# A change to a kernel

A Trainium2 kernel in raw Bass. Each change is traced through the code before it is run; then its result is given, and at the end why.

## The inputs

From the reference program:

~~~python
kernel_name = 'mk_seq_postln_d2_jaxref_r4_781a82'
~~~

The reference program's inputs, by name, type and shape:

~~~text
L0_attn_x: float32 [8, 512, 256]
L0_attn_in_proj_w: float32 [1024, 256]
L0_attn_conv_w: float32 [512, 1, 4]
L0_attn_conv_b: float32 [512]
L0_attn_x_proj_w: float32 [257, 512]
L0_attn_dt_proj_w: float32 [512, 1]
L0_attn_dt_proj_b: float32 [512]
L0_attn_A_log: float32 [1, 128]
L0_attn_norm_w: float32 [512]
L0_attn_out_proj_w: float32 [256, 512]
L0_ffn_w1_w: float32 [1024, 256]
L0_ffn_w1_s: float32 [1024]
L0_ffn_w2_w: float32 [1024, 256]
L0_ffn_w2_s: float32 [1024]
L0_ffn_h1_w: float32 [1024, 1024]
L0_ffn_h1_s: float32 [1024]
L0_ffn_h2_w: float32 [1024, 1024]
L0_ffn_h2_s: float32 [1024]
L0_ffn_w3_w: float32 [256, 1024]
L0_ffn_w3_s: float32 [256]
L1_attn_w_qkv: float32 [768, 256]
L1_attn_w_swiglu: float32 [512, 256]
L1_attn_w_out: float32 [256, 256]
L1_ffn_gate_w: float32 [256, 8]
L1_ffn_fc_w: float32 [8, 256, 1024]
L1_ffn_proj_w: float32 [8, 1024, 256]
~~~

## The kernel

This version passes the check below. Parts that the changes do not touch are left out, as marked.

~~~python
from contextlib import ExitStack
import concourse.bass as bass
from concourse import mybir
import numpy as np
F32 = mybir.dt.float32
BF16 = mybir.dt.bfloat16
U32 = mybir.dt.uint32
ALU = mybir.AluOpType
ACT = mybir.ActivationFunctionType
AX = mybir.AxisListType.X
P = 128
BATCH, SEQ, DIM = 8, 512, 256
INNER = 512
# ... lines 14 to 16 left out
EXPERTS = 8
TT = SEQ // P
# ... lines 19 to 23 left out
BLK = 32
# ... lines 25 to 30 left out
NORMS = 3
TILES = BATCH * TT
JOB = 256
# ... lines 34 to 39 stand in the diff
FIRST = 1
def hold(eng, passed):
    eng.sem_inc(passed, 1)
BY_DVE = (0, 1)
BY_PE = (2, 3)
def project_phase(nc, bank, d, used):
    with ExitStack() as ctx:
        def sb(name, shape, dt=F32):
            return ctx.enter_context(nc.sbuf_tensor(name, shape, dt))
# ... lines 49 to 52 left out
        def sem(name):
            counts.append(dma_sem(name))
            return counts[-1]
# ... lines 56 to 77 left out
        w_in = dma_sem("p_w_in")
        x_in = [dma_sem(f"p_x_in{q}") for q in range(2)]
# ... lines 80 to 110 left out
        def _(sp):
            for q in counts:
                sp.sem_inc(q, FIRST)
            for dst, src in ((wx, "wxT"), (cw, "conv_w"), (cb, "conv_b"), (ident, "ident"), (wbc, "wbcT"),
                             (dtw, "dt_w"), (dtb, "dt_b")):
                sp.dma_start(dst[:], d[src]).then_inc(wx_in if src == "wxT" else w_in, 16)
            def part_of(c, s):
                for key, cols in (("V_SEQ", slice(V_COL, B_COL)), ("B_SEQ", slice(B_COL, DT_COL)),
                                  ("DTD_SEQ", slice(DT_COL, CUT))):
                    sp.dma_start(d[key][c, s], part[:, s % 2, c, :, cols]).then_inc(part_out[s % 2], 16)
# ... lines 121 to 147 left out
        def _(pool):
            for s in range(BATCH):
                if s > 1:
                    pool.wait_ge(xi_ps, FIRST + (s - 1) * KI)
                pool.dma_start(xT[:, s % 2], d["xT"][s]).then_inc(x_in[s % 2], 16)
# ... lines 153 to 282 left out
        def _(dve):
# ... lines 284 to 329 left out
            def steps(s):
# ... lines 331 to 336 left out
                dve.scalar_tensor_tensor(out=val[:, s % 2, :, DT_COL:], in0=pre[:], scalar=0.0, in1=lnw[:],
                                         op0=ALU.max, op1=ALU.add).then_inc(val_ok, 1)
# ... lines 339 to 361 left out
LANES = 4
HALVES = BATCH // LANES
PAIR = 2
GROUPS = BATCH // PAIR
CHUNK = 64
CHUNKS = SEQ // CHUNK
HALF_STEPS = HALVES * CHUNK
SLOTS = GROUPS * CHUNK
STEPS = 4
ROW_BLOCKS = CHUNK // STEPS
YBLK = 16
RUNS = BATCH * (CHUNK + 1)
YBLKS = CHUNK // YBLK
DIAG = 8
RING = 4
BUFS = 2
# ... lines 378 to 408 left out
ORDER = sorted(USED_AT, key=lambda p: USED_AT[p])
# ... lines 410 to 418 left out
LATE = ("qk", "v", "swi", "wout")
# ... lines 420 to 423 left out
FULL = tuple(sorted(UNITS, key=lambda u: FIRST_USE[u]))
SHORT = tuple(n for n in FULL if n not in LATE)
TAIL = ("wz", "qk", "wo", "v", "w1a", "w2a", "w1b", "w2b", "swi", "wout", *(f"h1{j}" for j in range(KH)),
# ... lines 427 to 449 left out
QK_SQ_AT = {7: (0,), 8: (1,), 9: (2,), 10: (3,)}
QK_UNIT_AT = {12: ((0, 1), (1, 1)), 13: ((2, 1), (3, 1)), 14: ((0, 0), (1, 0)), 15: ((2, 0), (3, 0))}
# ... lines 452 to 457 stand in the diff
    at, per = slots.index(n), count // len(slots)
    return range(at * per, (at + 1) * per)
def freed_by(product, i):
    if product == "swi":
        return ("sg_free", KD, i) if i < KD else ("hh_ok", KD, i - KD)
    return (*FREED_BY[product], i)
def place(m, name):
    if isinstance(m, int) and m == 0:
        at = SHORT.index(name)
        return at % WRING, at // WRING + 1
    if isinstance(m, int) and m == CHUNKS:
        at = LATE.index(name)
    elif isinstance(m, int) and m == CHUNKS - 1:
        at = TAIL.index(name)
    else:
        at = FULL.index(name)
    return at % WRING, len(SHORT) // WRING + (m - 1) * (len(FULL) // WRING) + at // WRING + 1
def stream_phase(nc, bank, d, used):
    with ExitStack() as ctx:
        def sb(name, shape, dt=F32):
            return ctx.enter_context(nc.sbuf_tensor(name, shape, dt))
        def sem(name):
            used.append(nc.alloc_semaphore(name))
            return used[-1]
# ... lines 482 to 521 left out
        tiles = (lambda a: a.rearrange("p (b g t) -> p b g t", b=TT, g=BATCH))
        tiles_by_batch = (lambda a: a.rearrange("p (b g t) -> p g b t", b=TT, g=BATCH))
        w_in = sem("s_w_in")
# ... lines 525 to 528 left out
        in_v = [[sem(f"s_in_v{r}{f}") for f in range(HALVES)] for r in range(BUFS)]
        in_b = [[sem(f"s_in_b{r}{f}") for f in range(HALVES)] for r in range(BUFS)]
# ... lines 531 to 535 left out
        pool_kept = sem("s_pool_kept")
        dve_kept = sem("s_dve_kept")
        h_ok = sem("s_h_ok")
        diag_ok = sem("s_diag_ok")
        read_ok = sem("s_read_ok")
        y_cp = sem("s_y_cp")
        filled = sem("s_filled")
        pe_passed = sem("s_pe_passed")
        sp_passed = sem("s_sp_passed")
        in_w = [sem(f"m_in_w{r}") for r in range(WRING)]
        k_in = sem("m_k_in")
        set_ok = sem("m_set_ok")
        const_ok = sem("m_const_ok")
# ... lines 549 to 551 left out
        DMA_SEMS = "xT_in x_in out_dma".split()
# ... lines 553 to 558 left out
        def S(name, m=""):
# ... lines 560 to 563 left out
        def _(sp):
            def row_block(j, buf, lanes):
                if 0 in lanes:
                    sp.wait_ge(x_ps, (j + 1) * (GROUPS * STEPS))
                    hold(sp, sp_passed)
                    sp.wait_ge(e_ps, (j + 1) * (HALVES * STEPS))
# ... lines 570 to 573 left out
                for s in lanes:
                    q, hf = 32 * (s % LANES), s // LANES
                    sp.dma_start(vrow[q:q + PAIRS, buf, hf], d["V_STEPS"][s, :, j].partition_broadcast(PARTS)).then_inc(in_v[buf][hf], 16)
                    sp.dma_start(brow[q:q + PAIRS, buf, hf], d["B_STEPS"][s, :, j].unsqueeze(1).broadcast_to([PARTS, PARTS, STEPS * STATE])).then_inc(in_b[buf][hf], 16)
            def dt_rows(k, slot):
                sp.wait_ge(pool_kept, 2 * k + 2)
                hold(sp, sp_passed)
                sp.dma_start(decay[:, slot].rearrange("p l d -> p (l d)"), d["DTP_HALF"][k].partition_broadcast(P)
                             ).then_inc(in_dt[slot], 16)
# ... lines 583 to 607 left out
            def weights(m, name, before):
# ... lines 609 to 611 left out
                slot, _ = place(m, name)
                src = d["w3s"][("w3a", "w3b").index(name)] if name in ("w3a", "w3b") else d["units"][UNITS.index(name)]
                sp.dma_start(w[:, slot], src).then_inc(in_w[slot], 16)
# ... lines 615 to 619 left out
            def chunk_x(m):
# ... lines 621 to 623 left out
                sp.dma_start(xa[:], d["x_chunk"][m]).then_inc(S("x_in"), 16)
# ... lines 625 to 645 left out
            def body(c, m, last):
                for k in range(HALF_STEPS):
                    if not (last and k + RING >= HALF_STEPS):
                        dt_rows(c * HALF_STEPS + k + RING, k % RING)
                    j, r = (k - 2) // (HALVES * STEPS) + 1, (k - 2) % (HALVES * STEPS)
                    if k >= 2 and r < 4 and not (last and j == ROW_BLOCKS):
# ... lines 652 to 659 stand in the diff
                    if m is None and k == 24:
                        sp.wait_ge(w3_out, 32)
                        for i in range(WRING):
                            weights(0, SHORT[i], None)
# ... lines 664 to 672 left out
            sp.dma_start(unit[:], d["unit"]).then_inc(w_in, 16)
            sp.dma_start(a_log[:], d["A_log"]).then_inc(w_in, 16)
# ... lines 675 to 688 left out
            for c in range(2, CHUNKS - 1):
                body(c, c - 1, False)
            body(CHUNKS - 1, CHUNKS - 2, True)
            end = CHUNKS - 1
# ... lines 693 to 695 left out
                    store(end - 1)
                    stored(end - 1)
            for i in range(WRING):
# ... lines 699 to 705 stand in the diff
            pe.sem_inc(x_ps, X_CREDIT)
            pe.sem_inc(e_ps, E_CREDIT)
            pe.wait_ge(w_in, 32)
            def x_outer(c, n):
                t, g = n // GROUPS, n % GROUPS
                buf, hf, at = t // STEPS % BUFS, g // 2, t % STEPS
                if at == 0 and g % 2 == 0:
                    pe.wait_ge(in_v[buf][hf], (c * (ROW_BLOCKS // BUFS) + t // (STEPS * BUFS) + 1) * LANE_IN)
                    hold(pe, pe_passed)
                    pe.wait_ge(in_b[buf][hf], (c * (ROW_BLOCKS // BUFS) + t // (STEPS * BUFS) + 1) * LANE_IN)
# ... lines 716 to 723 left out
            def e_rows(c, k):
                t, hf = k // HALVES, k % HALVES
                buf = t // STEPS % BUFS
                if t % STEPS == 0 and hf == 0:
                    pe.wait_ge(in_e[buf], (c * (ROW_BLOCKS // BUFS) + t // (STEPS * BUFS) + 1) * HALVES * 16)
# ... lines 729 to 732 left out
            def contract(c, k):
# ... lines 734 to 738 left out
                at = t % YBLK
# ... lines 740 to 744 left out
            def loaded(m, name):
                slot, count = place(m, name)
                pe.wait_ge(in_w[slot], 16 * count)
            def bank_read(m, product, i, attn):
                at = ORDER.index((product, i)) - 1
                while not attn and ORDER[at][0] in OF_ATTENTION:
                    at -= 1
                before, j = ORDER[at]
# ... lines 753 to 757 left out
            def z(m, i, tail):
                if i == 0:
                    loaded(m, "wz")
                    pe.wait_ge(S("xT_in"), 16 * (m + 1))
                    if tail:
                        pe.wait_ge(h_ok, GROUPS + CHUNKS * SLOTS)
                        pe.wait_ge(S("x2_ok"), FIRST + m * 2)
                slot, _ = place(m, "wz")
# ... lines 766 to 776 left out
            def project(m, pair, i, tail):
# ... lines 778 to 780 left out
                slot, _ = place(m, "wo")
# ... lines 782 to 794 left out
            def gate(m, j, tail):
# ... lines 796 to 803 left out
                slot, _ = place(m, "w1a" if j < 4 else "w1b")
# ... lines 805 to 809 left out
            def up(m, j, tail):
                if j % 4 == 0:
                    loaded(m, "w2a" if j < 4 else "w2b")
                slot, _ = place(m, "w2a" if j < 4 else "w2b")
# ... lines 814 to 818 left out
            def hidden_1(m, j, ks, tail):
# ... lines 820 to 825 left out
                slot, _ = place(m, f"h1{j}")
# ... lines 827 to 831 left out
            def hidden_2(m, j, ks, tail):
# ... lines 833 to 838 left out
                slot, _ = place(m, f"h2{j}")
# ... lines 840 to 844 left out
            def mlp_out(m, pair, i, ks, tail):
# ... lines 846 to 850 left out
                for k in ks:
                    slot, _ = place(m, "w3a" if k < 4 else "w3b")
# ... lines 853 to 867 left out
            def q_and_k(m, i, tail):
# ... lines 869 to 873 left out
                slot, _ = place(m + 1, "qk")
# ... lines 875 to 892 left out
            def values(m, c, tail):
# ... lines 894 to 897 left out
                slot, _ = place(m + 1, "v")
# ... lines 899 to 903 left out
            def swiglu(m, i, tail):
# ... lines 905 to 911 left out
                slot, _ = place(m + 1, "swi")
# ... lines 913 to 918 left out
            def attended(m, pair, tail):
# ... lines 920 to 922 left out
                slot, _ = place(m + 1, "wout")
# ... lines 924 to 930 left out
            def mix(m, n, attn):
# ... lines 932 to 981 left out
                for pair in range(2):
                    if n == W3_AT[pair][0]:
                        bank_read(m, "w3", pair, attn)
                    if n in W3_AT[pair]:
                        at = W3_AT[pair].index(n)
# ... lines 987 to 1058 left out
        def _(act):
# ... lines 1060 to 1067 left out
            def diagonals(c, group):
                act.wait_ge(c_in, 16 * (c + 1))
                for hf in range(HALVES):
                    at = group % 2 * DIAG * (BLK + 1) + hf * YBLK
# ... lines 1072 to 1259 left out
            def body(c, m, last):
                attn = m is not None and not (isinstance(m, int) and m == 0)
                for k in range(HALF_STEPS):
# ... lines 1263 to 1271 left out
                    if k % (HALVES * DIAG) == 4:
                        group = k // (HALVES * DIAG) + 1
# ... lines 1274 to 1387 left out
        def _(dve):
# ... lines 1389 to 1407 left out
            def add(c, n):
# ... lines 1409 to 1436 left out
            def flat(t, pair):
# ... lines 1438 to 1611 left out
LEAD = 4
XS = 4
def expert_phase(nc, bank, d, out):
    with ExitStack() as ctx:
        def sb(name, shape, dt=F32):
            return ctx.enter_context(nc.sbuf_tensor(name, shape, dt))
# ... lines 1618 to 1624 stand in the diff
        fc = sb("e_fc", [P, 2, KD * HID])
        pj = sb("e_pj", [P, 2, KH * DIM])
        xs = sb("e_xs", [P, XS, JT, DIM])
        cT = sb("e_cT", [P, 2, KD, SEQ])
        hid = sb("e_hid", [P, 2, KH, JOB])
        made = sb("e_made", [P, 2, JT, DIM])
        top = sb("e_top", [P, 2, TILES, EXPERTS])
        ex = sb("e_ex", [P, TILES, EXPERTS])
        at = sb("e_at", [P, TILES, EXPERTS], U32)
        atf = sb("e_atf", [P, TILES, EXPERTS])
# ... lines 1635 to 1641 stand in the diff
        slotf = sb("e_slotf", [P, 2, TILES])
        slot = sb("e_slot", [P, 2, TILES], U32)
        whose = sb("e_whose", [P, JOBS])
        rows = sb("e_rows", [P, JOBS], U32)
        st = sb("e_st", [P, TILES, 6])
        mv = sb("e_mv", [P, TILES, 2])
        rstd = sb("e_rstd", [P, TILES])
        eps = sb("e_eps", [P, 1])
        w_in = sem("e_w_in")
# ... lines 1651 to 1659 stand in the diff
        xs_in = [sem(f"e_xs_in{k}") for k in range(XS)]
        fc_in = [sem(f"e_fc_in{k}") for k in range(2)]
        pj_in = [sem(f"e_pj_in{k}") for k in range(2)]
        T_ps, T_a, T_v = sem("e_T_ps"), sem("e_T_a"), sem("e_T_v")
        up_ps, up_ok, down_ps, made_ok = sem("e_up_ps"), sem("e_up_ok"), sem("e_down_ps"), sem("e_made_ok")
        made_out, made_free, sp_passed = sem("e_made_out"), sem("e_made_free"), sem("e_sp_passed")
        got_in = [sem(f"e_got_in{s}") for s in range(BATCH)]
        sum1, sum2, st_ok, mv_ok, ln_l, ln_ok, y_ok = (sem("e_" + n) for n in ("sum1", "sum2", "st_ok", "mv_ok", "ln_l",
                                                                              "ln_ok", "y_ok"))
        out_dma = sem("e_out_dma")
        NW = len(names)
        T0, D0 = 6, 4
        block = ctx.enter_context(nc.Block())
        @block.sync
        def _(sp):
            for k in names:
                sp.dma_start(w[k][:], d[k]).then_inc(w_in, 16)
            for s in range(BATCH):
# ... lines 1678 to 1686 stand in the diff
                sp.wait_ge(made_out, 16 * (j + 1))
# ... lines 1688 to 1697 stand in the diff
            for s in range(BATCH):
                sp.wait_ge(y_ok, (s + 1) * TT)
                sp.dma_start(out[s], got[:, 0, s * TT:(s + 1) * TT]).then_inc(out_dma, 16)
            sp.wait_ge(out_dma, 16 * BATCH)
        @block.gpsimd
        def _(pool):
            pool.memset(eps[:], LN_EPS).then_inc(eps_ok, 1)
            def fetch(j):
                if j >= 2:
                    pool.wait_ge(up_ps, LEAD + (j - 1) * (KH // 2))
                pool.indirect_dma_start(fc[:, j % 2], None, d["FC_ROWS"],
                                        bass.IndirectOffsetOnAxis(ap=rows[:, j:j + 1], axis=0)).then_inc(fc_in[j % 2], 16)
                if j >= 2:
# ... lines 1711 to 1728 stand in the diff
                    pool.indirect_dma_start(got[:, k, c], None, d["EXPERT_OUT"],
                                            bass.IndirectOffsetOnAxis(ap=slot[:, k, c:c + 1], axis=0)
                                            ).then_inc(got_in[c // TT], 16)
        @block.tensor
        def _(pe):
            for q in (T_ps, up_ps, down_ps):
                pe.sem_inc(q, LEAD)
            def product(dst, lhs, rhs, n):
                for k in range(n):
                    mm = pe.matmul(dst, lhs(k), rhs(k), start=(k == 0), stop=(k == n - 1))
                return mm
# ... lines 1740 to 1752 stand in the diff
                    pe.wait_ge(turn_v, s - 1)
                for k in range(KD):
                    for i in range(TT):
# ... lines 1756 to 1771 stand in the diff
                    for i in range(JT):
                        mm = pe.transpose(bank[:, T0 + k, i * P:(i + 1) * P], xs[:, j % XS, i, k * P:(k + 1) * P],
                                          w["ident"][:])
                mm.then_inc(T_ps, 1)
            def up(j, r, n):
                pe.wait_ge(fc_in[r], 16 * (n + 1))
                pe.wait_ge(T_a, LEAD + j + 1)
                pe.wait_ge(T_v, LEAD + j + 1)
                for m in range(KH):
                    if m % 2 == 0:
                        pe.wait_ge(up_ok, LEAD + j * (KH // 2) + m // 2 + 1 - 4)
# ... lines 1783 to 1787 left out
            def down(j, r, n):
                pe.wait_ge(pj_in[r], 16 * (n + 1))
                pe.wait_ge(up_ok, LEAD + (j + 1) * (KH // 2))
                pe.wait_ge(made_ok, LEAD + j + 1 - 2)
                for i in range(JT):
                    mm = product(bank[:, D0 + r, i * DIM:(i + 1) * DIM],
                                 lambda k: hid[:, r, k, i * P:(i + 1) * P],
                                 lambda k: pj[:, r, k * DIM:(k + 1) * DIM], KH)
# ... lines 1796 to 1798 left out
            for j in range(1, RUN):
# ... lines 1800 to 1802 left out
            down(RUN - 1, (RUN - 1) % 2, (RUN - 1) // 2)
        @block.scalar
# ... lines 1805 to 1817 stand in the diff
                act.activation(cT[:, 0, 0, 0:JOB], bank[:, T0, 0:JOB], ACT.Copy).then_inc(T_a, 1)
            def gelu(j, r):
                act.wait_ge(down_ps, LEAD + j - 1)
                for m in range(KH // 2):
                    act.wait_ge(up_ps, LEAD + j * (KH // 2) + m + 1)
# ... lines 1823 to 1826 left out
            for j in range(1, RUN):
# ... lines 1828 to 1830 left out
            for s in range(BATCH):
                tiles = slice(s * TT, (s + 1) * TT)
                act.wait_ge(mv_ok, (s + 1) * TT)
                act.activation(rstd[:, tiles], mv[:, tiles, 1], ACT.Ln, bias=eps[:, 0:1]).then_inc(ln_l, 1)
                act.wait_ge(ln_l, s + 1)
                act.activation(rstd[:, tiles], rstd[:, tiles], ACT.Exp, scale=-0.5).then_inc(ln_ok, 1)
        @block.vector
# ... lines 1838 to 1886 stand in the diff
                                   ).then_inc(jobs_ok, 1)
            dve.wait_ge(jobs_ok, MOST + 1)
            dve.tensor_tensor(jobs[:, 2], jobs[:, 1], jobs[:, 0], ALU.subtract).then_inc(jobs_ok, 1)
            dve.tensor_scalar(whose[:], w["job"][:], jobs[:, 1, 0:1], None, ALU.is_ge).then_inc(whose_ok, 1)
            for e in range(1, EXPERTS):
                dve.wait_ge(whose_ok, e)
                dve.scalar_tensor_tensor(out=whose[:], in0=w["job"][:], scalar=jobs[:, 1, e:e + 1], in1=whose[:],
                                         op0=ALU.is_ge, op1=ALU.add).then_inc(whose_ok, 1)
            dve.wait_ge(whose_ok, EXPERTS)
# ... lines 1896 to 1914 stand in the diff
            dve.wait_ge(share_ok, 1)
            dve.reciprocal(share[:, 1], share[:, 0]).then_inc(share_ok, 1)
            dve.wait_ge(share_ok, 2)
            dve.tensor_tensor(share[:, 2], first, share[:, 1], ALU.mult).then_inc(share_ok, 1)
            dve.tensor_tensor(share[:, 3], second, share[:, 1], ALU.mult).then_inc(share_ok, 1)
            def turned(j):
                dve.wait_ge(T_ps, LEAD + j + 1)
                dve.tensor_copy(cT[:, 0, 1, 0:JOB], bank[:, T0 + 1, 0:JOB]).then_inc(T_v, 1)
            def result(j, r):
                dve.wait_ge(made_free, LEAD + j)
                dve.wait_ge(down_ps, LEAD + j + 1)
# ... lines 1926 to 1933 left out
            for s in range(BATCH):
                mine = range(s * TT, (s + 1) * TT)
                dve.wait_ge(got_in[s], 16 * 2 * TT)
                for c in mine:
                    dve.scalar_tensor_tensor(out=x[:, c], in0=got[:, 0, c], scalar=share[:, 2, c:c + 1],
                                             in1=x[:, c], op0=ALU.mult, op1=ALU.add).then_inc(sum1, 1)
                for c in mine:
                    dve.wait_ge(sum1, c + 1)
                    dve.scalar_tensor_tensor(out=x[:, c], in0=got[:, 1, c], scalar=share[:, 3, c:c + 1],
                                             in1=x[:, c], op0=ALU.mult, op1=ALU.add).then_inc(sum2, 1)
# ... lines 1944 to 1951 left out
                for c in mine:
                    dve.tensor_scalar(got[:, 0, c], x[:, c], mv[:, c, 0:1], rstd[:, c:c + 1],
                                      ALU.subtract, ALU.mult).then_inc(y_ok, 1)
def block_kernel(nc, d, out):
    with ExitStack() as ctx:
        bank = ctx.enter_context(nc.psum_tensor("bank", [P, 8, BANK], F32))
# ... lines 1958 to 1962 left out
        c_ = nc.dram_tensor("c_cols", (BATCH * STATE, SEQ), F32, kind="Internal").ap()
# ... lines 1964 to 1970 left out
        d["V_STEPS"] = v.rearrange("(c s n t) d -> s c n (t d)", c=PARTS, s=BATCH, t=STEPS)
        d["B_STEPS"] = b_.rearrange("(c s n t) d -> s c n (t d)", c=PARTS, s=BATCH, t=STEPS)
# ... lines 1973 to 1985 stand in the diff
        for phase in (project_phase, stream_phase):
            used = []
# ... lines 1988 to 1991 left out
def kernel(**inputs):
    import concourse.bacc as _bacc
    from concourse.bass_utils import run_bass_kernel_spmd as _run
    g = {k: np.asarray(v) for k, v in inputs.items()}
    def tall(a):
        return a.reshape(a.shape[0] // P, P, -1).transpose(1, 0, 2)
    def row(a):
        return np.broadcast_to(a.reshape(1, -1), (P, a.size))
# ... lines 2000 to 2002 left out
    w_in = g["L0_attn_in_proj_w"]
# ... lines 2004 to 2008 left out
    parts = {"wz": tall(w_in[INNER:].T), "qk": qkv[:, :, 0:2 * DIM], "v": qkv[:, :, 2 * DIM:],
# ... lines 2010 to 2019 left out
    arrays = {
# ... lines 2021 to 2023 left out
        "xT": x.transpose(0, 2, 1).reshape(BATCH, KD, P, SEQ).transpose(0, 2, 1, 3),
        "x_tiles": x.reshape(BATCH, TT, P, DIM).transpose(0, 2, 1, 3),
        "wxT": tall(w_in[:INNER].T), "wbcT": tall(xp.T),
        "conv_w": tall(g["L0_attn_conv_w"][:, 0]), "conv_b": col(g["L0_attn_conv_b"]),
        "dt_w": row(g["L0_attn_dt_proj_w"]), "dt_b": row(g["L0_attn_dt_proj_b"]),
        "A_log": g["L0_attn_A_log"].T, "norm_w": col(g["L0_attn_norm_w"]),
        "s1": col(g["L0_ffn_w1_s"]), "s2": col(g["L0_ffn_w2_s"]), "sh1": col(g["L0_ffn_h1_s"]),
        "sh2": col(g["L0_ffn_h2_s"]), "s3": row(g["L0_ffn_w3_s"]),
        "gate": tall(g["L1_ffn_gate_w"]),
        "fc": np.stack([tall(a) for a in g["L1_ffn_fc_w"]]), "pj": np.stack([tall(a) for a in g["L1_ffn_proj_w"]]),
# ... lines 2034 to 2040 stand in the diff
    nc = _bacc.Bacc("TRN2", target_bir_lowering=False, num_devices=1)
    d, feed = {}, {}
    for k, a in arrays.items():
        a = np.ascontiguousarray(a)
        feed[f"in_{k}"] = a
        d[k] = nc.dram_tensor(f"in_{k}", a.shape, mybir.dt.from_np(a.dtype), kind="ExternalInput").ap()
    out = nc.dram_tensor("out", (BATCH, P, TT, DIM), F32, kind="ExternalOutput").ap()
# ... lines 2048 to 2051 left out
~~~

## The check

Each version is built for the chip and then run in the instruction-level simulator with its race detector on. The run must end, and the outputs must be finite and agree with the reference within bounds. A version can fail by a data race, a semaphore race, a deadlock, NaN or inf, wrong values, a read of memory that it has not written, or a refusal by the build. The simulator fills memory that was never written with NaN and refuses most reads of bytes that still belong to an earlier tile.

## Change 1, to the kernel above

~~~diff
--- before.py
+++ after.py
@@ -34,6 +34,7 @@
 JT = JOB // P
 JOBS = 2 * BATCH * SEQ // JOB + EXPERTS
 MOST = BATCH * SEQ // JOB
+REGION = BATCH * SEQ
 RUN = JOBS - 1
 LN_EPS = 1e-5
 RMS_EPS = 1.1920929e-07
@@ -452,6 +453,7 @@
 NORM_0_AT = {17: (0,), 18: (1, 2, 3)}
 NORM_2_AT = {106: (0,), 108: (1, 2, 3)}
 LATER = 3
+FILL_EVERY = 2
 STORE_AT = (OUT_AT[1] + 16) // 2
 DONE_AT = {u: USED_AT[p][1] // 2 for u, p in UNIT_OF.items()}
 def share(slots, n, count):
@@ -652,8 +654,8 @@
                         row_block(c * ROW_BLOCKS + j, j % BUFS, (2 * r, 2 * r + 1))
                     if k == 104 and not last:
                         c_cols(c + 1)
-                    if k % (HALVES * STEPS) == 0:
-                        sp.dma_start(d["SLOTS_FILL"][c * ROW_BLOCKS + k // (HALVES * STEPS)], d["x_rows"]
+                    if k % FILL_EVERY == 0:
+                        sp.dma_start(d["SLOTS_FILL"][(c * HALF_STEPS + k) // FILL_EVERY], d["x_rows"]
                                      ).then_inc(filled, 16)
                     if m is None and k == 8:
                         fold_out()
@@ -699,7 +701,7 @@
                 weights(CHUNKS, LATE[i], (end, TAIL[i - WRING]))
             store(end)
             stored(end)
-            sp.wait_ge(filled, 16 * ROW_BLOCKS * CHUNKS)
+            sp.wait_ge(filled, 16 * CHUNKS * HALF_STEPS // FILL_EVERY)
         @block.tensor
         def _(pe):
             pe.sem_inc(read_ok, READ_CREDIT)
@@ -1618,7 +1620,7 @@
         def sem(name):
             return ctx.enter_context(nc.semaphore(name))
         names = {"gate": [P, KD, EXPERTS], "ident": [P, P], "lane": [P, TILES * EXPERTS], "before": [P, P],
-                 "ones": [P, P], "fresh": [P, EXPERTS * TILES], "job": [P, JOBS], "pcol": [P, 1]}
+                 "ones": [P, P], "job": [P, JOBS], "pcol": [P, 1]}
         w = {k: sb("e_" + k, shape) for k, shape in names.items()}
         x = sb("e_x", [P, TILES, DIM])
         got = sb("e_got", [P, 2, TILES, DIM])
@@ -1635,7 +1637,18 @@
         pick = sb("e_pick", [P, 2, TILES, EXPERTS])
         both = sb("e_both", [P, TILES, EXPERTS])
         share = sb("e_share", [P, 4, TILES])
-        count = sb("e_count", [P, 3, EXPERTS, TILES])
+        cum = sb("e_cum", [P, TILES + 1, EXPERTS])
+        region = sb("e_region", [P, EXPERTS])
+        total = sb("e_total", [P, EXPERTS])
+        more = sb("e_more", [P, EXPERTS - 1])
+        moved = sb("e_moved", [P, EXPERTS])
+        slotd = sb("e_slotd", [P, 2, TILES])
+        slot_in = sb("e_slot_in", [P, 2, TILES], U32)
+        parts = sb("e_parts", [P, 2, EXPERTS - 1, JOBS])
+        of_job = sb("e_of_job", [P, 2, JOBS])
+        first_row = sb("e_first_row", [P, JOBS])
+        row_of = sb("e_row_of", [P, JT, JOBS])
+        source = sb("e_source", [P, JT, JOBS], U32)
         jobs = sb("e_jobs", [P, 3, EXPERTS])
         place = sb("e_place", [P, TILES, EXPERTS])
         placed = sb("e_placed", [P, 2, TILES, EXPERTS])
@@ -1651,9 +1664,11 @@
         x_in = [sem(f"e_x_in{s}") for s in range(BATCH)]
         turn_ps, turn_a, turn_v, lg_ps = sem("e_turn_ps"), sem("e_turn_a"), sem("e_turn_v"), sem("e_lg_ps")
         top_l, shifted, ex_ok, top_e, at_ok = (sem("e_" + n) for n in ("top_l", "shifted", "ex_ok", "top_e", "at_ok"))
-        atf_ok, pick_ok, both_ok, cnt_ps = (sem("e_" + n) for n in ("atf_ok", "pick_ok", "both_ok", "cnt_ps"))
-        cnt_ok, run_ok, jobs_ok, whose_ok, rows_ok = (sem("e_" + n) for n in ("cnt_ok", "run_ok", "jobs_ok",
-                                                                            "whose_ok", "rows_ok"))
+        atf_ok, pick_ok, both_ok, place_ps = (sem("e_" + n) for n in ("atf_ok", "pick_ok", "both_ok", "place_ps"))
+        cum_ok, total_ps, jobs_ok, whose_ok, rows_ok = (sem("e_" + n) for n in ("cum_ok", "total_ps", "jobs_ok",
+                                                                              "whose_ok", "rows_ok"))
+        region_ok, total_ok, in_ok, moved_ok = (sem("e_" + n) for n in ("region_ok", "total_ok", "in_ok", "moved_ok"))
+        parts_ok, of_job_ok, row_ok, source_ok = (sem("e_" + n) for n in ("parts_ok", "of_job_ok", "row_ok", "source_ok"))
         place_ok, placed_ok, slotf_ok, slot_ok, share_ok = (sem("e_" + n) for n in ("place_ok", "placed_ok", "slotf_ok",
                                                                                   "slot_ok", "share_ok"))
         scattered, all_out, eps_ok = sem("e_scattered"), sem("e_all_out"), sem("e_eps_ok")
@@ -1678,9 +1693,6 @@
                 sp.dma_start(x[:, s * TT:(s + 1) * TT], d["MIXED"][s]).then_inc(x_in[s], 16)
             sp.sem_inc(made_free, LEAD)
             sp.dma_start(made[:, 0, 0, 0:1], d["pcol"]).then_inc(made_out, 16)
-            sp.wait_ge(scattered, 16 * 2 * TILES)
-            for j in range(XS):
-                sp.dma_start(xs[:, j], d["SLOT_TILES"][j]).then_inc(xs_in[j], 16)
             def store(j, slot_):
                 sp.wait_ge(made_ok, LEAD + j + 1)
                 hold(sp, sp_passed)
@@ -1688,10 +1700,6 @@
                 sp.sem_inc(made_free, 1)
                 sp.dma_start(d["EXPERT_OUT_TILES"][j], made[:, slot_]).then_inc(made_out, 16)
             for j in range(RUN):
-                if j + XS < RUN:
-                    sp.wait_ge(T_ps, LEAD + j + 1)
-                    hold(sp, sp_passed)
-                    sp.dma_start(xs[:, j % XS], d["SLOT_TILES"][j + XS]).then_inc(xs_in[j % XS], 16)
                 store(j, j % 2)
             sp.wait_ge(made_out, 16 * (RUN + 1))
             sp.sem_inc(all_out, 1)
@@ -1711,18 +1719,32 @@
                     pool.wait_ge(down_ps, LEAD + j - 1)
                 pool.indirect_dma_start(pj[:, j % 2], None, d["PJ_ROWS"],
                                         bass.IndirectOffsetOnAxis(ap=rows[:, j:j + 1], axis=0)).then_inc(pj_in[j % 2], 16)
+            def tokens(j):
+                if j >= XS:
+                    pool.wait_ge(T_ps, LEAD + j - XS + 1)
+                for i in range(JT):
+                    pool.indirect_dma_start(xs[:, j % XS, i], None, d["SLOTS"],
+                                            bass.IndirectOffsetOnAxis(ap=source[:, i, j:j + 1], axis=0)
+                                            ).then_inc(xs_in[j % XS], 16)
+            for s in range(BATCH):
+                pool.wait_ge(x_in[s], 16)
+                pool.wait_ge(in_ok, s + 1)
+                for c in range(s * TT, (s + 1) * TT):
+                    for k in range(2):
+                        pool.indirect_dma_start(d["SLOTS"], bass.IndirectOffsetOnAxis(ap=slot_in[:, k, c:c + 1], axis=0),
+                                                x[:, c], None).then_inc(scattered, 16)
             pool.wait_ge(rows_ok, 1)
             for j in range(2):
                 fetch(j)
-            for s in range(BATCH):
-                pool.wait_ge(x_in[s], 16)
-            pool.wait_ge(slot_ok, 1)
-            for c in range(TILES):
-                for k in range(2):
-                    pool.indirect_dma_start(d["SLOTS"], bass.IndirectOffsetOnAxis(ap=slot[:, k, c:c + 1], axis=0),
-                                            x[:, c], None).then_inc(scattered, 16)
+            pool.wait_ge(source_ok, 1)
+            pool.wait_ge(scattered, 16 * 2 * TILES)
+            for j in range(XS):
+                tokens(j)
             for j in range(2, RUN):
                 fetch(j)
+                if j + 2 >= XS and j + 2 < RUN:
+                    tokens(j + 2)
+            pool.wait_ge(slot_ok, 1)
             pool.wait_ge(all_out, 1)
             for c in range(TILES):
                 for k in range(2):
@@ -1740,13 +1762,14 @@
             def logits(s):
                 pe.wait_ge(turn_a, s + 1)
                 pe.wait_ge(turn_v, s + 1)
+                if s >= 2:
+                    pe.wait_ge(shifted, s - 1)
                 for i in range(TT):
                     cols = slice((s * TT + i) * EXPERTS, (s * TT + i + 1) * EXPERTS)
-                    mm = product(bank[:, 4, cols], lambda k: cT[:, s % 2, k, i * P:(i + 1) * P],
+                    mm = product(bank[:, 4 + s % 2, cols], lambda k: cT[:, s % 2, k, i * P:(i + 1) * P],
                                  lambda k: w["gate"][:, k], KD)
                 mm.then_inc(lg_ps, 1)
-            pe.wait_ge(w_in, 16 * NW)
-            for s in range(BATCH):
+            def turned_x(s):
                 pe.wait_ge(x_in[s], 16)
                 if s >= 2:
                     pe.wait_ge(turn_a, s - 1)
@@ -1756,16 +1779,32 @@
                         mm = pe.transpose(bank[:, s % 2 * KD + k, i * P:(i + 1) * P],
                                           x[:, s * TT + i, k * P:(k + 1) * P], w["ident"][:])
                 mm.then_inc(turn_ps, 1)
-                if s:
+            def ranks(s):
+                tiles = slice(s * TT, (s + 1) * TT)
+                cols = slice(s * TT * EXPERTS, (s + 1) * TT * EXPERTS)
+                pe.wait_ge(both_ok, s + 1)
+                if s >= 2:
+                    pe.wait_ge(place_ok, s - 1)
+                pe.matmul(bank[:, 6 + s % 2, cols], w["before"][:], both[:, tiles].rearrange("p c e -> p (c e)"),
+                          start=True, stop=False)
+                pe.wait_ge(cum_ok, (s + 1) * TT)
+                pe.matmul(bank[:, 6 + s % 2, cols], w["ones"][:], cum[:, tiles].rearrange("p c e -> p (c e)"),
+                          start=False, stop=True).then_inc(place_ps, 1)
+            pe.wait_ge(w_in, 16 * NW)
+            for s in range(BATCH + 2):
+                if s < BATCH:
+                    turned_x(s)
+                if 1 <= s <= BATCH:
                     logits(s - 1)
-            logits(BATCH - 1)
-            pe.wait_ge(both_ok, 1)
-            flat = both[:].rearrange("p c e -> p (c e)")
-            pe.matmul(bank[:, 5, 0:TILES * EXPERTS], w["before"][:], flat, start=True, stop=True).then_inc(cnt_ps, 1)
-            pe.matmul(bank[:, 6, 0:TILES * EXPERTS], w["ones"][:], flat, start=True, stop=True).then_inc(cnt_ps, 1)
-            pe.wait_ge(place_ok, 2)
+                if s >= 2:
+                    ranks(s - 2)
+            pe.wait_ge(cum_ok, TILES + 1)
+            pe.wait_ge(shifted, BATCH)
+            pe.matmul(bank[:, 4, 0:EXPERTS], w["ones"][:], cum[:, TILES], start=True, stop=True).then_inc(total_ps, 1)
+            pe.wait_ge(in_ok, BATCH)
+            pe.wait_ge(total_ok, 1)
             def turn(j):
-                pe.wait_ge(xs_in[j % XS], 16 * (j // XS + 1))
+                pe.wait_ge(xs_in[j % XS], 16 * JT * (j // XS + 1))
                 pe.wait_ge(T_a, LEAD + j)
                 pe.wait_ge(T_v, LEAD + j)
                 for k in range(KD):
@@ -1805,13 +1844,17 @@
         def _(act):
             for q in (T_a, up_ok):
                 act.sem_inc(q, LEAD)
+            def numerators(s):
+                act.wait_ge(shifted, s + 1)
+                act.activation(ex[:, s * TT:(s + 1) * TT], ex[:, s * TT:(s + 1) * TT], ACT.Exp).then_inc(ex_ok, 1)
             for s in range(BATCH):
                 act.wait_ge(turn_ps, s + 1)
                 if s >= 2:
                     act.wait_ge(lg_ps, s - 1)
                 act.activation(cT[:, s % 2, 0], bank[:, s % 2 * KD], ACT.Copy).then_inc(turn_a, 1)
-            act.wait_ge(shifted, 1)
-            act.activation(ex[:], ex[:], ACT.Exp).then_inc(ex_ok, 1)
+                if s:
+                    numerators(s - 1)
+            numerators(BATCH - 1)
             act.wait_ge(lg_ps, BATCH)
             def turned(j):
                 act.wait_ge(T_ps, LEAD + j + 1)
@@ -1838,49 +1881,72 @@
         def _(dve):
             for q in (T_v, made_ok):
                 dve.sem_inc(q, LEAD)
-            per_expert = [P, TILES, EXPERTS]
-            for s in range(BATCH):
+            of_group = [P, TT, EXPERTS]
+            logit = [bank[:, 4 + r, 0:TILES * EXPERTS].rearrange("p (c e) -> p c e", e=EXPERTS) for r in range(2)]
+            rank = [bank[:, 6 + r, 0:TILES * EXPERTS].rearrange("p (c e) -> p c e", e=EXPERTS) for r in range(2)]
+            def turned_x(s):
                 dve.wait_ge(turn_ps, s + 1)
                 if s >= 2:
                     dve.wait_ge(lg_ps, s - 1)
                 dve.tensor_copy(cT[:, s % 2, 1], bank[:, s % 2 * KD + 1]).then_inc(turn_v, 1)
-            dve.wait_ge(lg_ps, BATCH)
-            for c in range(TILES):
-                dve.max(top[:, 0, c], bank[:, 4, c * EXPERTS:(c + 1) * EXPERTS]).then_inc(top_l, 1)
-            logit = bank[:, 4, 0:TILES * EXPERTS].rearrange("p (c e) -> p c e", e=EXPERTS)
-            dve.wait_ge(top_l, TILES)
-            dve.tensor_tensor(ex[:], logit, top[:, 0, :, 0:1].broadcast_to(per_expert), ALU.subtract
-                              ).then_inc(shifted, 1)
-            dve.wait_ge(ex_ok, 1)
-            for c in range(TILES):
-                dve.max(top[:, 1, c], ex[:, c]).then_inc(top_e, 1)
-            for c in range(TILES):
-                dve.wait_ge(top_e, c + 1)
-                dve.max_index(at[:, c], top[:, 1, c], ex[:, c]).then_inc(at_ok, 1)
-            dve.wait_ge(at_ok, TILES)
-            dve.tensor_copy(atf[:], at[:]).then_inc(atf_ok, 1)
-            dve.wait_ge(atf_ok, 1)
+            def choose(s):
+                group, tiles = range(s * TT, (s + 1) * TT), slice(s * TT, (s + 1) * TT)
+                dve.wait_ge(lg_ps, s + 1)
+                for c in group:
+                    dve.max(top[:, 0, c], bank[:, 4 + s % 2, c * EXPERTS:(c + 1) * EXPERTS]).then_inc(top_l, 1)
+                dve.wait_ge(top_l, (s + 1) * TT)
+                dve.tensor_tensor(ex[:, tiles], logit[s % 2][:, tiles], top[:, 0, tiles, 0:1].broadcast_to(of_group),
+                                  ALU.subtract).then_inc(shifted, 1)
+                dve.wait_ge(ex_ok, s + 1)
+                for c in group:
+                    dve.max(top[:, 1, c], ex[:, c]).then_inc(top_e, 1)
+                for c in group:
+                    dve.wait_ge(top_e, c + 1)
+                    dve.max_index(at[:, c], top[:, 1, c], ex[:, c]).then_inc(at_ok, 1)
+                dve.wait_ge(at_ok, (s + 1) * TT)
+                dve.tensor_copy(atf[:, tiles], at[:, tiles]).then_inc(atf_ok, 1)
+                dve.wait_ge(atf_ok, s + 1)
+                for k in range(2):
+                    dve.tensor_tensor(pick[:, k, tiles], lane[:, tiles], atf[:, tiles, k:k + 1].broadcast_to(of_group),
+                                      ALU.is_equal).then_inc(pick_ok, 1)
+                dve.wait_ge(pick_ok, 2 * (s + 1))
+                dve.tensor_tensor(both[:, tiles], pick[:, 0, tiles], pick[:, 1, tiles], ALU.add).then_inc(both_ok, 1)
+                dve.wait_ge(both_ok, s + 1)
+                for c in group:
+                    dve.wait_ge(cum_ok, c + 1)
+                    dve.tensor_tensor(cum[:, c + 1], cum[:, c], both[:, c], ALU.add).then_inc(cum_ok, 1)
+            def index(s):
+                tiles = slice(s * TT, (s + 1) * TT)
+                dve.wait_ge(place_ps, s + 1)
+                dve.tensor_tensor(place[:, tiles], rank[s % 2][:, tiles], region[:].unsqueeze(1).broadcast_to(of_group),
+                                  ALU.add).then_inc(place_ok, 1)
+                dve.wait_ge(place_ok, s + 1)
+                for k in range(2):
+                    dve.tensor_tensor(placed[:, k, tiles], pick[:, k, tiles], place[:, tiles], ALU.mult
+                                      ).then_inc(placed_ok, 1)
+                dve.wait_ge(placed_ok, 2 * (s + 1))
+                dve.tensor_reduce(slotf[:, :, tiles], placed[:, :, tiles], AX, ALU.add).then_inc(slotf_ok, 1)
+                dve.wait_ge(slotf_ok, s + 1)
+                dve.tensor_copy(slot_in[:, :, tiles], slotf[:, :, tiles]).then_inc(in_ok, 1)
+            dve.memset(cum[:, 0], 0.0).then_inc(cum_ok, 1)
             dve.wait_ge(w_in, 16 * NW)
             lane = w["lane"][:].rearrange("p (c e) -> p c e", e=EXPERTS)
-            for k in range(2):
-                dve.tensor_tensor(pick[:, k], lane, atf[:, :, k:k + 1].broadcast_to(per_expert), ALU.is_equal
-                                  ).then_inc(pick_ok, 1)
-            dve.wait_ge(pick_ok, 2)
-            dve.tensor_tensor(both[:], pick[:, 0], pick[:, 1], ALU.add).then_inc(both_ok, 1)
-            dve.wait_ge(cnt_ps, 2)
-            tiles, running, earlier = count[:, 0], count[:, 1], count[:, 2]
-            dve.tensor_copy(tiles, bank[:, 6, 0:TILES * EXPERTS].rearrange("p (c e) -> p e c", e=EXPERTS)
-                            ).then_inc(cnt_ok, 1)
-            dve.wait_ge(cnt_ok, 1)
-            dve.tensor_tensor_scan(running.rearrange("p e c -> p (e c)"), w["fresh"][:],
-                                   tiles.rearrange("p e c -> p (e c)"), 0.0, ALU.mult, ALU.add).then_inc(run_ok, 1)
-            dve.wait_ge(run_ok, 1)
-            dve.tensor_tensor(earlier, running, tiles, ALU.subtract).then_inc(run_ok, 1)
-            total = running[:, :, TILES - 1]
-            dve.tensor_scalar(jobs[:, 0], total, 0.0, None, ALU.is_gt).then_inc(jobs_ok, 1)
+            dve.tensor_scalar(region[:], lane[:, 0], float(REGION), None, ALU.mult).then_inc(region_ok, 1)
+            dve.wait_ge(region_ok, 1)
+            for s in range(BATCH + 2):
+                if s < BATCH:
+                    turned_x(s)
+                if 1 <= s <= BATCH:
+                    choose(s - 1)
+                if s >= 2:
+                    index(s - 2)
+            dve.wait_ge(total_ps, 1)
+            dve.tensor_copy(total[:], bank[:, 4, 0:EXPERTS]).then_inc(total_ok, 1)
+            dve.wait_ge(total_ok, 1)
+            dve.tensor_scalar(jobs[:, 0], total[:], 0.0, None, ALU.is_gt).then_inc(jobs_ok, 1)
             for m in range(1, MOST):
                 dve.wait_ge(jobs_ok, m)
-                dve.scalar_tensor_tensor(out=jobs[:, 0], in0=total, scalar=float(m * JOB), in1=jobs[:, 0],
+                dve.scalar_tensor_tensor(out=jobs[:, 0], in0=total[:], scalar=float(m * JOB), in1=jobs[:, 0],
                                          op0=ALU.is_gt, op1=ALU.add).then_inc(jobs_ok, 1)
             dve.wait_ge(jobs_ok, MOST)
             dve.tensor_tensor_scan(jobs[:, 1], w["ones"][:, 0:EXPERTS], jobs[:, 0], 0.0, ALU.mult, ALU.add
@@ -1896,19 +1962,49 @@
             dve.tensor_scalar(whose[:], whose[:], float(EXPERTS - 1), float(P), ALU.min, ALU.mult).then_inc(whose_ok, 1)
             dve.wait_ge(whose_ok, EXPERTS + 1)
             dve.tensor_scalar(rows[:], whose[:], w["pcol"][:, 0:1], None, ALU.add).then_inc(rows_ok, 1)
+            dve.tensor_tensor(more[:], total[:, 1:], total[:, 0:EXPERTS - 1], ALU.subtract).then_inc(parts_ok, 1)
+            dve.wait_ge(parts_ok, 1)
+            for e in range(EXPERTS - 1):
+                dve.tensor_scalar(parts[:, 0, e], w["job"][:], jobs[:, 1, e:e + 1], jobs[:, 0, e:e + 1],
+                                  ALU.is_ge, ALU.mult).then_inc(parts_ok, 1)
+                dve.tensor_scalar(parts[:, 1, e], w["job"][:], jobs[:, 1, e:e + 1], more[:, e:e + 1],
+                                  ALU.is_ge, ALU.mult).then_inc(parts_ok, 1)
+            dve.wait_ge(parts_ok, 1 + 2 * (EXPERTS - 1))
+            for q in range(2):
+                dve.tensor_reduce(of_job[:, q], parts[:, q].rearrange("p e j -> p j e"), AX, ALU.add
+                                  ).then_inc(of_job_ok, 1)
+            dve.wait_ge(of_job_ok, 2)
+            dve.tensor_tensor(of_job[:, 0], w["job"][:], of_job[:, 0], ALU.subtract).then_inc(of_job_ok, 1)
+            dve.tensor_scalar(of_job[:, 1], of_job[:, 1], total[:, 0:1], -1.0, ALU.add, ALU.add).then_inc(of_job_ok, 1)
+            dve.wait_ge(of_job_ok, 4)
+            dve.tensor_scalar(of_job[:, 0], of_job[:, 0], float(JOB), w["pcol"][:, 0:1], ALU.mult, ALU.add
+                              ).then_inc(of_job_ok, 1)
+            dve.tensor_scalar(of_job[:, 1], of_job[:, 1], 0.0, None, ALU.max).then_inc(of_job_ok, 1)
+            dve.tensor_scalar(first_row[:], whose[:], float(REGION // P), None, ALU.mult).then_inc(of_job_ok, 1)
+            dve.wait_ge(of_job_ok, 7)
+            for i in range(JT):
+                dve.scalar_tensor_tensor(out=row_of[:, i], in0=of_job[:, 0], scalar=float(i * P), in1=of_job[:, 1],
+                                         op0=ALU.add, op1=ALU.min).then_inc(row_ok, 1)
+            for i in range(JT):
+                dve.wait_ge(row_ok, i + 1)
+                dve.tensor_tensor(row_of[:, i], row_of[:, i], first_row[:], ALU.add).then_inc(row_ok, 1)
+            dve.wait_ge(row_ok, 2 * JT)
+            dve.tensor_copy(source[:], row_of[:]).then_inc(source_ok, 1)
             dve.wait_ge(jobs_ok, MOST + 2)
-            dve.wait_ge(run_ok, 2)
-            dve.scalar_tensor_tensor(out=earlier, in0=jobs[:, 2].unsqueeze(2).broadcast_to([P, EXPERTS, TILES]),
-                                     scalar=float(JOB), in1=earlier, op0=ALU.mult, op1=ALU.add).then_inc(place_ok, 1)
-            dve.wait_ge(place_ok, 1)
-            dve.tensor_tensor(place[:], bank[:, 5, 0:TILES * EXPERTS].rearrange("p (c e) -> p c e", e=EXPERTS),
-                              earlier.rearrange("p e c -> p c e"), ALU.add).then_inc(place_ok, 1)
-            dve.wait_ge(place_ok, 2)
+            dve.scalar_tensor_tensor(out=moved[:], in0=jobs[:, 2], scalar=float(JOB), in1=region[:], op0=ALU.mult,
+                                     op1=ALU.subtract).then_inc(moved_ok, 1)
+            dve.wait_ge(moved_ok, 1)
+            dve.wait_ge(slotf_ok, BATCH)
             for k in range(2):
-                dve.tensor_tensor(placed[:, k], pick[:, k], place[:], ALU.mult).then_inc(placed_ok, 1)
-            dve.wait_ge(placed_ok, 2)
-            dve.tensor_reduce(slotf[:], placed[:], AX, ALU.add).then_inc(slotf_ok, 1)
-            dve.wait_ge(slotf_ok, 1)
+                dve.tensor_tensor(placed[:, k], pick[:, k],
+                                  moved[:].unsqueeze(1).broadcast_to([P, TILES, EXPERTS]), ALU.mult
+                                  ).then_inc(placed_ok, 1)
+            dve.wait_ge(placed_ok, 2 * (BATCH + 1))
+            dve.tensor_reduce(slotd[:], placed[:], AX, ALU.add).then_inc(slotf_ok, 1)
+            dve.wait_ge(slotf_ok, BATCH + 1)
+            dve.wait_ge(in_ok, BATCH)
+            dve.tensor_tensor(slotf[:], slotf[:], slotd[:], ALU.add).then_inc(slotf_ok, 1)
+            dve.wait_ge(slotf_ok, BATCH + 2)
             dve.tensor_copy(slot[:], slotf[:]).then_inc(slot_ok, 1)
             first, second = top[:, 1, :, 0], top[:, 1, :, 1]
             dve.tensor_tensor(share[:, 0], first, second, ALU.add).then_inc(share_ok, 1)
@@ -1973,13 +2069,12 @@
         d["DTD_STEPS"] = dtd.rearrange("(c n t h l) d -> h n c t (l d)", c=PARTS, t=STEPS, h=HALVES, l=LANES)
         d["DTP_HALF"] = dtp.rearrange("(k l) d -> k (l d)", l=LANES)
         mixed = nc.dram_tensor("mixed", (BATCH, P, TT, DIM), F32, kind="Internal").ap()
-        slots = nc.dram_tensor("slots", (JOBS * JOB, DIM), F32, kind="Internal").ap()
+        slots = nc.dram_tensor("slots", (EXPERTS * REGION, DIM), F32, kind="Internal").ap()
         outs = nc.dram_tensor("expert_out", (RUN * JOB, DIM), F32, kind="Internal").ap()
         d["MIXED"] = mixed
         d["SLOTS"], d["EXPERT_OUT"] = slots, outs
-        d["SLOTS_FILL"] = slots.rearrange("(n r) d -> n r d", n=CHUNKS * ROW_BLOCKS)
-        d["x_rows"] = d["x_tiles"].rearrange("s p i d -> (s p i) d")[0:JOBS * JOB // (CHUNKS * ROW_BLOCKS)]
-        d["SLOT_TILES"] = slots.rearrange("(j i p) d -> j p i d", i=JT, p=P)
+        d["SLOTS_FILL"] = slots.rearrange("(n r) d -> n r d", n=CHUNKS * HALF_STEPS // FILL_EVERY)
+        d["x_rows"] = d["x_tiles"].rearrange("s p i d -> (s p i) d")[0:EXPERTS * REGION * FILL_EVERY // (CHUNKS * HALF_STEPS)]
         d["EXPERT_OUT_TILES"] = outs.rearrange("(j i p) d -> j p i d", i=JT, p=P)
         d["FC_ROWS"] = d["fc"].rearrange("e p k h -> (e p) (k h)")
         d["PJ_ROWS"] = d["pj"].rearrange("e p k h -> (e p) (k h)")
@@ -2034,7 +2129,6 @@
         "ident": np.eye(P, dtype=np.float32),
         "lane": row(np.tile(np.arange(EXPERTS, dtype=np.float32), TILES)),
         "before": np.triu(np.ones((P, P), np.float32), 1), "ones": np.ones((P, P), np.float32),
-        "fresh": row(np.tile((np.arange(TILES) > 0).astype(np.float32), EXPERTS)),
         "job": row(np.arange(JOBS, dtype=np.float32)), "pcol": np.arange(P, dtype=np.float32).reshape(P, 1),
         "unit": np.ones((P, P), np.float32).astype(mybir.dt.np(BF16)),
     }
~~~

### Trace

1. The hunks in order.
- `REGION` = 4096 and `FILL_EVERY` = 2 are new.
- Stream phase: the `SLOTS_FILL` DMA runs every second `k`, and the final wait on `filled` changes.
- Expert phase: `fresh` and `count` go; `cum`, `region`, `total`, `more`, `moved`, `slotd`, `slot_in`, `parts`, `of_job`, `first_row`, `row_of` and `source` come, with new semaphores.
- SP loses its `xs` loads with their waits on `scattered` and `T_ps`.
- Pool scatters per batch through `slot_in` and gathers `xs` through `source`.
- PE: logits in bank 4 + s%2, ranks in bank 6 + s%2, totals in bank 4, and `xs_in` counted with `JT`.
- ACT: `numerators` per batch.
- DVE: `choose` and `index` per batch, then `source`, `moved`, `slotd`, `slot`.
- DRAM: `slots` grows to 32768 rows.

2. Fill. `HALF_STEPS` = 128 and `CHUNKS` = 8 give 512 fills of 32768/512 = 64 rows, and `x_rows` is 32768·2/1024 = 64 rows. The last index is (7·128+126)//2 = 511. The wait is 16·8·128//2 = 8192, the full total. The first `body` calls are left out. The larger counter value is new, and the Trainium skill does not say what maximum a semaphore holds.

3. Deadlock in the routing loop? PE trip s runs `turned_x(s)`, `logits(s-1)`, `ranks(s-2)`. DVE trip s runs `turned_x(s)`, `choose(s-1)`, `index(s-2)`.
- Trip 1: DVE `choose(0)` needs `lg_ps` ≥ 1, which PE gives after `turn_a` and `turn_v` ≥ 1. It then raises `shifted` to 1 and waits `ex_ok` ≥ 1. ACT runs `numerators(0)` after copy 1, which needs `turn_ps` ≥ 2; PE's `turned_x(1)` comes before `logits(0)`.
- Trip 2: `logits(1)` needs `turn_v` ≥ 2, given in DVE trip 1. `ranks(0)` needs `both_ok` ≥ 1, also from DVE trip 1. `choose(1)` needs `numerators(1)`, after ACT copy 2, which needs `turn_ps` ≥ 3 and `lg_ps` ≥ 1.
- Trip 8: `choose(7)` is served by the trailing `numerators(BATCH - 1)`.
- Trip 9: `ranks(7)` needs `place_ok` ≥ 6, from `index(5)` in DVE trip 7.
Every wait points to an earlier trip or an earlier line, so no cycle forms.

4. `cum` ordering. The memset makes `cum_ok` 1, and the add that writes `cum[:, c + 1]` makes it c+2. The add waits for c+1, the writer of `cum[:, c]`. `ranks(s)` reads `cum[4s..4s+3]`; the writer of index 4s+3 raises the count to 4s+4 = `(s + 1) * TT`, which matches. The total matmul waits for 33, the writer of `cum[:, 32]`.

5. PSUM banks 4 and 5. `logits(s)` writes bank 4 + s%2 after `shifted` ≥ s−1, the last read of `choose(s-2)`; the `max` reads precede it through `top_l`. `start=True` for tile i clears the bits of the bank, but the previous group has closed and its data stays, as the Trainium skill's page "PSUM — Partial Sum Buffer" states. The total matmul waits `shifted` ≥ 8. DVE reads it after `total_ps`, and PE waits `total_ok` before `turn`, `up` and `down` reuse banks.

6. PSUM banks 6 and 7. `ranks(s)` opens and closes one group with no other matmul between, after `place_ok` ≥ s−1, the read in `index(s-2)`. `place_ok` now counts only in `index`. `turn` writes banks 6 and 7 after `in_ok` ≥ 8, which follows the last rank read. Each new DVE read of PSUM has at most one PSUM tensor input.

7. Values. The rank is before·both plus ones·`cum[c]`: earlier partitions of tile c plus all partitions of earlier tiles. It stays below 4096 per expert, so `slot_in` = e·4096 + rank is unique and below 32768.
- For job j of expert e, `parts[:, 0]` sums `jobs[:, 0]` over finished experts, the start job. The sum of `more` plus `total[:, 0]` telescopes to `total[e]`.
- The row is min((j−start)·256 + i·128 + p, max(total−1, 0)) plus `whose`·32 = e·4096.
- Empty experts have an end equal to the previous end, so they are counted as passed, consistently with `whose`.
- `slot` = e·4096 + rank + start·256 − e·4096, the old slot. All values are below 2^24.
- A spare job with `total[7]` = 0 reads row 7·4096, which the fill wrote.

8. New DVE neighbours after `rows`.
- `more` reads `total`, ordered by `total_ok`.
- `parts` reads `jobs[:, 1]`, ordered by the printed `wait_ge(jobs_ok, MOST + 1)`, and `more`, ordered by `parts_ok` ≥ 1. The reduce waits for 15.
- `of_job_ok`: the reduces give 2, two in-place ops give 4, three ops give 7. Each stage waits for its predecessor's total.
- `row_ok`: the writes give 1 and 2. The add for i=0 waits for 1, and the add for i=1 waits for 2. The page "PSUM — Partial Sum Buffer" calls the VectorE queue strict FIFO, so the second increment is the write of `row_of[:, 1]`.
- `moved` waits `jobs_ok` ≥ `MOST + 2`.

9. Write-after-read on DVE. `placed` is rewritten after `slotf_ok` ≥ 8, the last reduce in `index`. `slotf` is updated after `in_ok` ≥ 8 and `slotf_ok` ≥ 9. `placed_ok` goes 16 → 18 = 2·9. The `share` lines read `top[:, 1]`, ordered by the `top_e` waits up to 32. `ex` is written by DVE, exponentiated by ACT after `shifted`, and read after `ex_ok`, on disjoint tile slices per batch.

10. Pool DMAs. The scatter for s waits `x_in[s]` and `in_ok` ≥ s+1. The gathers wait `source_ok` and the full `scattered` total of 1024.
- `tokens(j)` for j ≥ 4 waits `T_ps` ≥ LEAD + j − 3, the turn of job j−4, the previous reader of the slot.
- That turn itself waited for `xs_in` at 32·(j//4). The next pair on the same semaphore is therefore issued only after the wait passed, and each wait is for a full total.
- The loop covers `tokens(4)` to `tokens(38)` with RUN = 39.
- `fetch(j)` needs `up` and `down` of j−2, which need turns up to about j−1, whose tokens were issued earlier. The PE job order is left out.
- The destination `xs[:, j % XS, i]` is [128, 256], the same form as `got[:, k, c]`.

11. Removed waits. `x` is overwritten by DVE after `got_in`, which follows the Pool wait on `scattered`. `cT[:, 0]` is rewritten after `T_ps`, and `logits(6)` completed before `shifted` ≥ 8. The DRAM fill against the scatter crosses the phase boundary, whose lines are left out. SBUF growth is about 4 KiB per partition against about 4 KiB freed by `count` and `fresh`.

12. No fault follows from the printed lines. The riskiest new access is the gather from `SLOTS` into `xs`, closed by `pool.wait_ge(scattered, 16 * 2 * TILES)` and the `T_ps` wait in `tokens`. The open risks are the 8192 count on `filled` and the run time of 512 fills. The forecast is a pass.

Verdict before the run: it passes the check (chance of passing: 66 in 100).

### Result

The version passed the check. It also gave the right result on a Trainium2 chip.

## Why change 1 passed

A near version failed with a data race:

~~~text
PsumBankConflict: PSUM bank conflict (core 0): DVE READ(bank) and the earlier PE WRITE(bank) both use PSUM bank 4, partitions 0-31, and nothing orders them: the earlier instruction is PE instruction #12006 and engine DVE is only synchronized with PE instructions through #11992.
Prior Instruction I-57878 :  PE Matmult out=[dt.float32@bank_set+2096:[[4096, 128], [1, 8]]] in=[dt.float32@e_gate_set+8:[[16, 128], [1, 8]], dt.float32@e_cT_set+1792:[[2048, 128], [1, 128]]] start_tensor_calc=False stop_tensor_calc=True tile_size=(128, 128) tile_position=(0, 0) 
[cut]
~~~

From that version to this one (the hunks that bear on the fault; 10 others are left out):

~~~diff
--- before.py
+++ after.py
@@ -1760,7 +1763,9 @@
                 pe.wait_ge(turn_a, s + 1)
                 pe.wait_ge(turn_v, s + 1)
+                if s >= 2:
+                    pe.wait_ge(shifted, s - 1)
                 for i in range(TT):
                     cols = slice((s * TT + i) * EXPERTS, (s * TT + i + 1) * EXPERTS)
-                    mm = product(bank[:, 4, cols], lambda k: cT[:, s % 2, k, i * P:(i + 1) * P],
+                    mm = product(bank[:, 4 + s % 2, cols], lambda k: cT[:, s % 2, k, i * P:(i + 1) * P],
                                  lambda k: w["gate"][:, k], KD)
                 mm.then_inc(lg_ps, 1)
@@ -1779,8 +1784,10 @@
                 cols = slice(s * TT * EXPERTS, (s + 1) * TT * EXPERTS)
                 pe.wait_ge(both_ok, s + 1)
-                pe.matmul(bank[:, 5, cols], w["before"][:], both[:, tiles].rearrange("p c e -> p (c e)"),
+                if s >= 2:
+                    pe.wait_ge(place_ok, s - 1)
+                pe.matmul(bank[:, 6 + s % 2, cols], w["before"][:], both[:, tiles].rearrange("p c e -> p (c e)"),
                           start=True, stop=False)
                 pe.wait_ge(cum_ok, (s + 1) * TT)
-                pe.matmul(bank[:, 5, cols], w["ones"][:], cum[:, tiles].rearrange("p c e -> p (c e)"),
+                pe.matmul(bank[:, 6 + s % 2, cols], w["ones"][:], cum[:, tiles].rearrange("p c e -> p (c e)"),
                           start=False, stop=True).then_inc(place_ps, 1)
             pe.wait_ge(w_in, 16 * NW)
@@ -1875,6 +1883,6 @@
                 dve.sem_inc(q, LEAD)
             of_group = [P, TT, EXPERTS]
-            logit = bank[:, 4, 0:TILES * EXPERTS].rearrange("p (c e) -> p c e", e=EXPERTS)
-            rank = bank[:, 5, 0:TILES * EXPERTS].rearrange("p (c e) -> p c e", e=EXPERTS)
+            logit = [bank[:, 4 + r, 0:TILES * EXPERTS].rearrange("p (c e) -> p c e", e=EXPERTS) for r in range(2)]
+            rank = [bank[:, 6 + r, 0:TILES * EXPERTS].rearrange("p (c e) -> p c e", e=EXPERTS) for r in range(2)]
             def turned_x(s):
                 dve.wait_ge(turn_ps, s + 1)
@@ -1886,7 +1894,7 @@
                 dve.wait_ge(lg_ps, s + 1)
                 for c in group:
-                    dve.max(top[:, 0, c], bank[:, 4, c * EXPERTS:(c + 1) * EXPERTS]).then_inc(top_l, 1)
+                    dve.max(top[:, 0, c], bank[:, 4 + s % 2, c * EXPERTS:(c + 1) * EXPERTS]).then_inc(top_l, 1)
                 dve.wait_ge(top_l, (s + 1) * TT)
-                dve.tensor_tensor(ex[:, tiles], logit[:, tiles], top[:, 0, tiles, 0:1].broadcast_to(of_group),
+                dve.tensor_tensor(ex[:, tiles], logit[s % 2][:, tiles], top[:, 0, tiles, 0:1].broadcast_to(of_group),
                                   ALU.subtract).then_inc(shifted, 1)
                 dve.wait_ge(ex_ok, s + 1)
@@ -1911,5 +1919,5 @@
                 tiles = slice(s * TT, (s + 1) * TT)
                 dve.wait_ge(place_ps, s + 1)
-                dve.tensor_tensor(place[:, tiles], rank[:, tiles], region[:].unsqueeze(1).broadcast_to(of_group),
+                dve.tensor_tensor(place[:, tiles], rank[s % 2][:, tiles], region[:].unsqueeze(1).broadcast_to(of_group),
                                   ALU.add).then_inc(place_ok, 1)
                 dve.wait_ge(place_ok, s + 1)
~~~

The weakest place is PSUM in the routing loop, where PE and DVE now work on neighbouring batches at once. Before the change, `dve.wait_ge(lg_ps, BATCH)` held every logit read until all logits were written. Now `choose(s)` waits only for `lg_ps` ≥ s+1, so `logits(s+1)` can run beside it.

The deciding rule is in the Trainium skill's page "PSUM — Partial Sum Buffer": two engines on one bank and quadrant collide even at disjoint columns. The message applies the same rule.

The near version kept all logits in `bank[:, 4, cols]`. The write named, I-57878, has output offset 2096 = 4·512 + 48, so columns 48 to 55, tile 6. Its `e_cT` offset 1792 = 1024 + 512 + 256 gives s%2 = 1, k = 1, i = 2. That is `logits(1)`. The DVE read is not printed. Of the printed reads of bank 4, only those in `choose(0)` come before a wait for `lg_ps` ≥ 2, and they waited only for `logits(0)`.

Here `bank[:, 4 + s % 2, cols]` sends `logits(1)` to bank 5. `pe.wait_ge(shifted, s - 1)` holds the reuse of a bank until `choose(s-2)` has read it. `ranks` has the same guard through `6 + s % 2` and `pe.wait_ge(place_ok, s - 1)`; the near version kept all ranks in bank 5, which would likely collide with `index(s-1)`, but the message names only bank 4.

The trace in hindsight. Steps 5 and 6 decided it, with the alternating banks and the waits on `shifted` and `place_ok`. Step 12 named the gather from `SLOTS` as riskiest, but the near version failed on the logit bank.

Step 11 is false in "SBUF growth is about 4 KiB": the twelve new tensors total 5052 bytes per partition, against 4096 freed.

Step 2 (first `body` calls), step 10 (PE job order) and step 11 (phase boundary) rested on left-out lines. The passes in the simulator and on the chip show that the count of 8192 on `filled` and the 512 fills did no harm in these runs.

To carry over. When a change turns one PE-then-DVE pass over a PSUM bank into a per-batch pipeline, check by bank, not by column. Where the accesses share a quadrant, the write for batch s+1 must go to a different bank from the read of batch s or be ordered with that read, one waiting for the other, and each reuse of a bank must wait for its last reader.
